# Duplicating the K half of a_k with a third ScalarE evacuation instead of a DMA, with the qk_hi counts rescaled

A Trainium2 kernel in raw Bass, reviewed for correctness before it was run.

## The reference

~~~python
import numpy as np
import jax
import jax.numpy as jnp
def _softmax(x, axis=-1):
    return jax.nn.softmax(x, axis=axis)
def _gelu(x):
    return jax.nn.gelu(x, approximate=True)
def _silu(x):
    return jax.nn.silu(x)
def _sigmoid(x):
    return jax.nn.sigmoid(x)
def _layernorm(x, axis=-1, eps=1e-5):
    m = jnp.mean(x, axis=axis, keepdims=True)
    v = jnp.var(x, axis=axis, keepdims=True)
    return (x - m) / jnp.sqrt(v + eps)
def _scatter_add(tgt, idx, src, axis=0):
    return tgt.at[idx].add(src)
def _segment_sum(src, seg, n):
    return jax.ops.segment_sum(src, seg, n)
kernel_name = 'mk_conv_seq_d1_conv_nchw512_d5b107'
def setup_inputs(seed: int = 0):
    np.random.seed(seed)
    _w = jnp.asarray
    def _rec_inputs():
        import jax
        import jax.numpy as jnp
        _gk = jax.random.key(seed)
        x = 7.22e-05 + 1 * jax.random.normal(jax.random.fold_in(_gk, 1), (16, 512, 32, 32), jnp.float32)
        return x
    x = _rec_inputs()
    def _L0_conv_setup():
        import jax, jax.numpy as jnp
        import numpy as np
        NUM_HEADS = 8
        NUM_GROUPS = 32
        EPS = 1e-05
        def group_norm(x, scale, bias):
            b, c, t = x.shape
            xg = x.reshape(b, NUM_GROUPS, c // NUM_GROUPS, t)
            mean = xg.mean(axis=(2, 3), keepdims=True)
            var = xg.var(axis=(2, 3), keepdims=True)
            xn = ((xg - mean) * jax.lax.rsqrt(var + EPS)).reshape(b, c, t)
            return xn * scale[None, :, None] + bias[None, :, None]
        key = jax.random.key(seed)
        ks = jax.random.split(key, 3)
        b, c, h, w = (16, 512, 32, 32)
        x = jax.random.normal(ks[0], (b, c, h, w), dtype=jnp.float32)
        gn_scale = jnp.ones((c,), jnp.float32)
        gn_bias = jnp.zeros((c,), jnp.float32)
        w_qkv = jax.random.normal(ks[1], (3 * c, c), jnp.float32) * c ** (-0.5)
        b_qkv = jnp.zeros((3 * c,), jnp.float32)
        w_proj = jax.random.normal(ks[2], (c, c), jnp.float32) * c ** (-0.5)
        b_proj = jnp.zeros((c,), jnp.float32)
        return {'x': x, 'gn_scale': gn_scale, 'gn_bias': gn_bias, 'w_qkv': w_qkv, 'b_qkv': b_qkv, 'w_proj': w_proj, 'b_proj': b_proj}
    _L0_conv_all = _L0_conv_setup()
    _L0_conv_in = {k: v for k, v in _L0_conv_all.items() if k in ('gn_scale', 'gn_bias', 'w_qkv', 'b_qkv', 'w_proj', 'b_proj', )}
    del _L0_conv_all
    return {
        "x": x,
        "L0_conv_gn_scale": _L0_conv_in["gn_scale"],
        "L0_conv_gn_bias": _L0_conv_in["gn_bias"],
        "L0_conv_w_qkv": _L0_conv_in["w_qkv"],
        "L0_conv_b_qkv": _L0_conv_in["b_qkv"],
        "L0_conv_w_proj": _L0_conv_in["w_proj"],
        "L0_conv_b_proj": _L0_conv_in["b_proj"],
    }
def reference(x, L0_conv_gn_scale, L0_conv_gn_bias, L0_conv_w_qkv, L0_conv_b_qkv, L0_conv_w_proj, L0_conv_b_proj):
    import jax
    import jax.numpy as jnp
    def _L0_conv_ref(x, gn_scale, gn_bias, w_qkv, b_qkv, w_proj, b_proj):
        import jax, jax.numpy as jnp
        import numpy as np
        NUM_HEADS = 8
        NUM_GROUPS = 32
        EPS = 1e-05
        def group_norm(x, scale, bias):
            b, c, t = x.shape
            xg = x.reshape(b, NUM_GROUPS, c // NUM_GROUPS, t)
            mean = xg.mean(axis=(2, 3), keepdims=True)
            var = xg.var(axis=(2, 3), keepdims=True)
            xn = ((xg - mean) * jax.lax.rsqrt(var + EPS)).reshape(b, c, t)
            return xn * scale[None, :, None] + bias[None, :, None]
        b, c, h, w = x.shape
        t = h * w
        xf = x.reshape(b, c, t)
        xn = group_norm(xf, gn_scale, gn_bias)
        qkv = jnp.einsum('oc,bct->bot', w_qkv, xn) + b_qkv[None, :, None]
        dh = c // NUM_HEADS
        qkv = qkv.reshape(b * NUM_HEADS, 3 * dh, t)
        q, k, v = jnp.split(qkv, 3, axis=1)
        scale = dh ** (-0.25)
        logits = jnp.einsum('bct,bcs->bts', q * scale, k * scale)
        weight = jax.nn.softmax(logits.astype(jnp.float32), axis=-1).astype(logits.dtype)
        attn = jnp.einsum('bts,bcs->bct', weight, v)
        attn = attn.reshape(b, c, t)
        out = jnp.einsum('oc,bct->bot', w_proj, attn) + b_proj[None, :, None]
        return (xf + out).reshape(b, c, h, w)
    def _gn(v, G=32, eps=1e-5):
        B_, C_, H_, W_ = v.shape
        g = v.reshape(B_, G, C_ // G, H_, W_)
        m = jnp.mean(g, axis=(2, 3, 4), keepdims=True)
        s = jnp.var(g, axis=(2, 3, 4), keepdims=True)
        return ((g - m) / jnp.sqrt(s + eps)).reshape(v.shape)
    def _ln_c(v, eps=1e-6):
        m = jnp.mean(v, axis=1, keepdims=True)
        s = jnp.var(v, axis=1, keepdims=True)
        return (v - m) / jnp.sqrt(s + eps)
    def _ln_t(v, eps=1e-5):
        m = jnp.mean(v, axis=-1, keepdims=True)
        s = jnp.var(v, axis=-1, keepdims=True)
        return (v - m) / jnp.sqrt(s + eps)
    def _to_tokens(v):
        B_, C_, H_, W_ = v.shape
        return v.reshape(B_, C_, H_ * W_).transpose(0, 2, 1)
    def _from_tokens(t, like):
        B_, C_, H_, W_ = like.shape
        return t.transpose(0, 2, 1).reshape(B_, C_, H_, W_)
    x = _L0_conv_ref(x, L0_conv_gn_scale, L0_conv_gn_bias, L0_conv_w_qkv, L0_conv_b_qkv, L0_conv_w_proj, L0_conv_b_proj)
    return x
_drawn_inputs = setup_inputs
def setup_inputs(seed=0):
    import zlib
    import numpy as np
    out = dict(_drawn_inputs(seed))
    spreads = {'L0_conv_gn_scale': (1.0, 0.545),
     'L0_conv_gn_bias': (0.0, 0.1),
     'L0_conv_b_qkv': (0.0, 0.1),
     'L0_conv_b_proj': (0.0, 0.1)}
    factors = {}
    for name, (base, spread) in spreads.items():
        noise = np.random.default_rng([zlib.crc32(name.encode()), seed]).standard_normal(out[name].shape)
        drawn = base * np.exp(spread * noise) if base else spread * noise
        out[name] = jnp.asarray(drawn.astype(out[name].dtype))
    for name, factor in factors.items():
        out[name] = (out[name] * factor).astype(out[name].dtype)
    return out
~~~

## The kernel before

This version passed the check below.

Parts that the change does not touch are left out, as marked.

~~~python
from contextlib import ExitStack
import concourse.bass as bass
from concourse import mybir
F32 = mybir.dt.float32
F32R = mybir.dt.float32r
F16 = mybir.dt.float16
ALU = mybir.AluOpType
ACT = mybir.ActivationFunctionType
AX = mybir.AxisListType
B, C, T = 16, 512, 1024
HEADS, DH = 8, 64
GROUPS, EPS = 32, 1e-5
P = 128
KT = C // P
PAIRS = HEADS // 2
ITERS = B * PAIRS
NS = T // P
HALF = 512
QK_SCALE = float(DH) ** -0.25
XN_MAX = 128.0
V_RANGE = 32768.0
P_SHIFT = 4 * 0.6931471805599453
VW = 2 * DH + 2
OT_BANK = 3
PL_ON_DVE = (0, 1, 7)
# ... lines 26 to 86 left out
def attention_block(nc, x_in, gn_scale, gn_bias, w_qkv, b_qkv, w_proj, b_proj,
                    ident_in, group_in, mask_in, out, w_dram):
    ctx = ExitStack()
    def sb(name, shape, dt=F32):
        return ctx.enter_context(nc.sbuf_tensor(name, shape, dt))
    def sem(name):
        return ctx.enter_context(nc.semaphore(name))
    with ctx:
# ... lines 95 to 102 left out
        w_p = sb("w_p", [P, 2 * C], F32R)
        a_q = [sb(f"a_q{x}", [P, T], F32R) for x in range(2)]
        a_k = [sb(f"a_k{x}", [P, T], F32R) for x in range(2)]
        b_q = [sb(f"b_q{x}", [P, T], F32R) for x in range(2)]
        b_k = [sb(f"b_k{x}", [P, T], F32R) for x in range(2)]
# ... lines 108 to 113 left out
        neg_max = sb("neg_max", [P, NS])
        o_low = sb("o_low", [P, 9 * DH])
        o_sum = sb("o_sum", [P, 9 * DH])
        r_sum = sb("r_sum", [P, 9])
        o_n = sb("o_n", [P, NS * P])
        at_h = sb("at_h", [P, T], F32R)
        at_l = sb("at_l", [P, T], F32R)
        acc = sb("acc", [P, KT * T])
        qk_bias = sb("qk_bias", [P, HEADS])
        p_bias = sb("p_bias", [P, PAIRS * KT])
        v_bias = sb("v_bias", [P, PAIRS])
        v_inv = sb("v_inv", [P, PAIRS])
        v_scl = sb("v_scl", [P, PAIRS])
        b_cols = sb("b_cols", [P, 16])
        dots = sb("dots", [P, 16])
        bn = sb("bn", [P, 12])
        mv = sb("mv", [P, 2])
        g_mean = sb("g_mean", [P, 1])
        dev = sb("dev", [P, 1])
        var_in = sb("var_in", [P, 1])
        var_eps = sb("var_eps", [P, 1])
        rstd = sb("rstd", [P, 1])
        minus_half = sb("minus_half", [P, 1])
        p_shift = sb("p_shift", [P, 1])
        one_row = sb("one_row", [P, T // 2])
        logits = ctx.enter_context(nc.psum_tensor("logits", [P, T], F32))
        o_ps = ctx.enter_context(nc.psum_tensor("o_ps", [P, 3 * HALF], F32))
        fill = [ctx.enter_context(nc.psum_tensor(f"fill{k}", [P, HALF], F32)) for k in range(3)]
        const_loaded = sem("const_loaded")
        w_loaded = [sem(f"w_loaded{k}") for k in range(2)]
        const_set = sem("const_set")
        w_scaled = sem("w_scaled")
        w_steps = sem("w_steps")
        wt_hi = sem("wt_hi")
        wt_raw = sem("wt_raw")
        w_stored = [sem(f"w_stored{k}") for k in range(2)]
        fill_ready = sem("fill_ready")
        fill_free = sem("fill_free")
        wqk_in = [sem(f"wqk_in{x}") for x in range(2)]
        wv_in = sem("wv_in")
        wp_in = sem("wp_in")
        xs_in = sem("xs_in")
        acc_in = sem("acc_in")
        acc_out = sem("acc_out")
        dup_k = [sem(f"dup_k{x}") for x in range(2)]
        dup_q = [sem(f"dup_q{x}") for x in range(2)]
        logits_ready = sem("logits_ready")
        pv_done = sem("pv_done")
        exp_done = sem("exp_done")
        ph_done = sem("ph_done")
        pl_dve = sem("pl_dve")
        pl_pool = sem("pl_pool")
        qk_hi = sem("qk_hi")
        vt_hi = sem("vt_hi")
        at_hi = sem("at_hi")
        o_low_done = sem("o_low_done")
        r_done = sem("r_done")
        o_sum_done = sem("o_sum_done")
        o_n_done = sem("o_n_done")
        neg_done = sem("neg_done")
        bn_done = sem("bn_done")
        x_steps = sem("x_steps")
        rstd_done = sem("rstd_done")
        y_done = sem("y_done")
        xn_hi = sem("xn_hi")
        xn_lo = sem("xn_lo")
        raw = [p_f[:, k * HALF:(k + 1) * HALF] for k in range(2)]
        gamma = p_f[:, 2 * HALF:3 * HALF]
        beta = p_f[:, 3 * HALF:4 * HALF]
        scaled = [p_f[:, (4 + k) * HALF:(5 + k) * HALF] for k in range(2)]
        waste = p_f[:, 6 * HALF:7 * HALF]
        wt_f = p_f[:, 7 * HALF:8 * HALF]
        st_h = [at_h[:, k * HALF:(k + 1) * HALF] for k in range(2)]
        st_l = [at_l[:, k * HALF:(k + 1) * HALF] for k in range(2)]
        NQK, NV, NP = HEADS, PAIRS, KT
        NW = NQK + NV + NP
        def w_rows(n):
            if n < NQK:
                r = n * 3 * DH
                return [(w_qkv[r:r + P, :], b_qkv[r:r + P], 0, P)]
            if n < NQK + NV:
                return [(w_qkv[r:r + DH, :], b_qkv[r:r + DH], x * DH, DH)
                        for x in range(2) for r in [(2 * (n - NQK) + x) * 3 * DH + 2 * DH]]
            r = (n - NQK - NV) * P
            return [(w_proj[r:r + P, :], b_proj[r:r + P], 0, P)]
        def w_loads(n):
            return len(w_rows(n))
        set_up = []
        for n in range(NW):
# ... lines 203 to 211 left out
        def for_parts(eng, body):
            for part in parts:
                if part.first == part.last:
                    body(part, part.first)
                else:
                    with eng.Fori(part.first, part.last + 1) as i:
                        body(part, i)
        def wait(eng, s, value):
            if isinstance(value, int) and value <= 0:
                return
# ... lines 222 to 232 left out
        def xn_at(t, batch, j, a, n):
            return t[:, bass.ds((batch % 2) * (KT * T) + j * T + a, n)]
        def wait_low(eng, n, s):
            k, s4 = (n, s - 4) if s >= 4 else (n - 1, s + 4)
            on_dve = s4 in PL_ON_DVE
            same = [t for t in range(NS) if (t in PL_ON_DVE) == on_dve]
            count = k * len(same) + same.index(s4) + 1
            wait(eng, pl_dve if on_dve else pl_pool, count)
        def wait_low_of(eng, n, s):
            on_dve = s in PL_ON_DVE
            same = [t for t in range(NS) if (t in PL_ON_DVE) == on_dve]
            eng.wait_ge(pl_dve if on_dve else pl_pool, n * len(same) + same.index(s) + 1)
        def wait_apart(eng, s, value):
            if isinstance(value, int):
                return wait(eng, s, value)
            value = eng.to_reg(value)
            eng.wait_ge(const_set, 6 + CONST_DVE)
            eng.wait_ge(s, value)
        block = ctx.enter_context(nc.Block())
        @block.sync
        def _(eng):
            eng.dma_start(ident[:, :], ident_in).then_inc(const_loaded, 16)
            eng.dma_start(group_mean[:, :], group_in).then_inc(const_loaded, 16)
            eng.dma_start(own_tile[:, :], mask_in).then_inc(const_loaded, 16)
            eng.dma_start(gamma, gn_scale.rearrange("(a n) -> a n", a=1).to_broadcast([P, C])).then_inc(const_loaded, 16)
            eng.dma_start(beta, gn_bias.rearrange("(a n) -> a n", a=1).to_broadcast([P, C])).then_inc(const_loaded, 16)
            for n in range(NW):
                for _, bias, p0, k in w_rows(n):
                    eng.dma_start(b_cols[p0:p0 + k, n:n + 1], bias.rearrange("(p a) -> p a", a=1))\
                        .then_inc(const_loaded, 16)
            for n in range(NW):
                if n >= 2:
                    eng.wait_ge(fill_ready, number_of["wt", n - 2] + 1)
                for src, _, p0, k in w_rows(n):
                    eng.dma_start(raw[n % 2][p0:p0 + k, :], src).then_inc(w_loaded[n % 2], 16)
                if n == 3:
                    for o in range(KT):
                        eng.dma_start(acc[:, o * T:(o + 1) * T], x_in[0, o * P:(o + 1) * P, :])\
                            .then_inc(acc_in, 16)
                    eng.dma_start(xs[:, :], x_in[0, 0:P, :]).then_inc(xs_in, 16)
            for j in range(1, KT):
                eng.wait_ge(xn_lo, j)
                eng.dma_start(xs[:, :], x_in[0, j * P:(j + 1) * P, :]).then_inc(xs_in, 16)
            for k in range(2):
                eng.wait_ge(w_stored[k], 16 * NW)
            eng.dma_start(w_qk[0][:, :].bitcast(F32), w_dram[0, :, 0, :]).then_inc(wqk_in[0], 16)
            eng.dma_start(w_v[:, :].bitcast(F32), w_dram[0, :, 2, :]).then_inc(wv_in, 16)
            def loads(part, i, closes=False):
                if part.xprep:
                    wait(eng, xn_lo, KT + i)
                    eng.dma_start(xs[:, :], x_in[i // PAIRS + 1, bass.ds((i % PAIRS) * P, P), :])\
                        .then_inc(xs_in, 16)
                if part.tail:
                    wait(eng, at_hi, 2 * (i - 1) + 1)
                    eng.dma_start(w_p[:, :].bitcast(F32), w_dram[(i - 1) % PAIRS, :, 3, :]).then_inc(wp_in, 16)
                if i_max(part) < ITERS - 1:
                    wait(eng, qk_hi, 4 * (2 * i + 1) + 4)
                    eng.dma_start(w_qk[1][:, :].bitcast(F32), w_dram[(i + 1) % PAIRS, :, 1, :]).then_inc(wqk_in[1], 16)
                if i_max(part) < ITERS - 2:
                    wait(eng, qk_hi, 4 * (2 * i + 2) + 4)
                    eng.dma_start(w_qk[0][:, :].bitcast(F32), w_dram[(i + 2) % PAIRS, :, 0, :]).then_inc(wqk_in[0], 16)
                    wait(eng, vt_hi, 2 * (i + 1) + 1)
                    eng.dma_start(w_v[:, :].bitcast(F32), w_dram[(i + 2) % PAIRS, :, 2, :]).then_inc(wv_in, 16)
                if closes:
                    finish_batch(part, i)
            def i_max(part):
                return part.last
            def finish_batch(part, i):
                b = i // PAIRS
                for o in range(KT):
                    u = ("proj", 2 * o + 1)
                    eng.wait_ge(fill_free, part.number(i, u, 0 if o < 2 else 1) + 1)
                    eng.dma_start(out[b - 1, o * P:(o + 1) * P, :], acc[:, o * T:(o + 1) * T])\
                        .then_inc(acc_out, 16)
                for o in range(KT):
                    eng.wait_ge(acc_out, 16 * KT * b)
                    eng.dma_start(acc[:, o * T:(o + 1) * T], x_in[b, o * P:(o + 1) * P, :])\
                        .then_inc(acc_in, 16)
            main = parts[2]
            for part in parts:
                if part is main:
                    with eng.Fori(0, B - 2) as b:
                        with eng.Fori(0, PAIRS - 1) as r:
                            loads(main, b * PAIRS + r + 1)
                        loads(main, b * PAIRS + PAIRS, closes=True)
                    with eng.Fori(0, PAIRS - 1) as r:
                        loads(main, r + (main.last - PAIRS + 2))
                else:
                    loads(part, part.first, closes=part.first == ITERS - PAIRS)
            eng.wait_ge(at_hi, 2 * (ITERS - 1) + 1)
            eng.dma_start(w_p[:, :].bitcast(F32), w_dram[PAIRS - 1, :, 3, :]).then_inc(wp_in, 16)
            for o in range(KT):
                eng.wait_ge(fill_free, epilogue + 2 + 2 * o + 2)
                eng.dma_start(out[B - 1, o * P:(o + 1) * P, :], acc[:, o * T:(o + 1) * T])\
                    .then_inc(acc_out, 16)
            eng.wait_ge(acc_out, 16 * KT * B)
        @block.gpsimd
        def _(eng):
            eng.memset(minus_half[:, :], -0.5).then_inc(const_set, 1)
            eng.memset(p_shift[:, :], P_SHIFT).then_inc(const_set, 1)
            eng.memset(one_row[:, :], 1.0).then_inc(const_set, 1)
            for x in range(2):
                eng.memset(v_t[x][:, :], 1.0).then_inc(const_set, 1)
            eng.memset(p_bias[:, :], 0.0).then_inc(const_set, 1)
            def inverse_std(n, number):
                eng.wait_ge(fill_free, number + 1)
                wait(eng, y_done, n)
                eng.tensor_tensor(rstd[:, :], var_eps[:, :], minus_half[:, :], ALU.pow)\
                    .then_inc(rstd_done, 1)
# ... lines 342 to 350 left out
            def low_parts(i, x, s):
                g = (2 * i + x) * NS + s
                eng.wait_ge(ph_done, g + 1)
                wait(eng, pv_done, g - 3)
                r = (s % 4) * T
                eng.tensor_tensor(p_l[:, r:r + T], p_f[:, r:r + T], p_h[:, r:r + T], ALU.subtract)\
# ... lines 357 to 370 left out
        def _(eng):
            eng.wait_ge(const_set, 6 + CONST_DVE)
            for n in range(NW):
# ... lines 374 to 382 left out
                else:
# ... lines 384 to 392 left out
                    a.then_inc(wt_hi, 1)
                wait(eng, wt_hi, n + 1)
                wait(eng, fill_free, u + 1)
                for part, st in enumerate((st_h, st_l)):
                    if n < NQK:
                        dst = w_dram[n // 2, :, n % 2, part * C:(part + 1) * C]
                        src = st[n % 2].bitcast(F32)
                    elif n < NQK + NV:
                        dst = w_dram[n - NQK, :, 2, part * C:(part + 1) * C]
                        src = st[n % 2].bitcast(F32)
                    else:
                        c = part * C + (n - NQK - NV) * P
                        dst = w_dram[:, :, 3, c:c + P].rearrange("k p c -> p k c")
                        src = st[n % 2].bitcast(F32).rearrange("p (k c) -> p k c", k=KT)
                    eng.dma_start(dst, src).then_inc(w_stored[n % 2], 16)
            def norm_tile(n, batch, j):
                wait_apart(eng, y_done, n + 1)
                eng.activation(xn_at(xn_h, batch, j, 0, T), xs[:, :], ACT.Copy).then_inc(xn_hi, 1)
            for j in range(KT):
                norm_tile(j, 0, j)
            def body(part, i):
                att = part.first >= 0
                for x in part.steps:
                    y = 1 - x
                    n = 2 * i + x
                    for s in range(NS):
                        g = n * NS + s
                        r = (s % 4) * T
                        if att:
                            eng.wait_ge(logits_ready, g + 1)
                            wait(eng, exp_done, g - 3)
                            wait(eng, ph_done, g - 3)
                            wait_low(eng, n, s)
                            eng.activation(p_f[:, r:r + T], logits[:, :], ACT.Exp, bias=p_shift[:, :])\
                                .then_inc(exp_done, 1)
                        if s == 1 and (att and not (x == 0 and part.first == 0)):
                            eng.wait_ge(pv_done, n * NS)
                            wait(eng, o_sum_done, n - 1)
                            eng.wait_ge(r_done, n)
                            eng.activation(nine(o_low), o_tiles(DH + 1, 2 * DH + 1), ACT.Copy)\
                                .then_inc(o_low_done, 1)
                        if att:
                            eng.wait_ge(exp_done, g + 1)
                            wait(eng, pv_done, g - 3)
                            eng.activation(p_h[:, r:r + T], p_f[:, r:r + T], ACT.Copy).then_inc(ph_done, 1)
                        for u in part.slots[x][s]:
                            ps = fill[part.bank(u, x)]
                            if u[0] in ("qk", "vt", "ot"):
                                wait_apart(eng, fill_ready, part.number(i, u, x) + 1)
                            if u[0] == "qk":
                                h, c = u[1], u[2] * HALF
                                head = (n + 1) % HEADS
                                for dst, lo, hi in ((a_q[h], 0, DH), (a_k[h], DH, P)):
                                    eng.activation(dst[lo:hi, c:c + HALF], ps[lo:hi, :], ACT.Identity,
                                                   bias=qk_bias[lo:hi, bass.ds(head, 1)])\
                                        .then_inc(qk_hi, 1)
                            elif u[0] == "vt":
                                eng.activation(v_cols(u[1], 0, DH),
                                               ps[:, :].rearrange("p (s d) -> p s d", s=NS), ACT.Copy)\
                                    .then_inc(vt_hi, 1)
                            elif u[0] == "ot":
                                c = u[1] * HALF
                                eng.activation(at_h[:, c:c + HALF], ps[:, :], ACT.Copy).then_inc(at_hi, 1)
                        if s == 1 and part.slots[x][1] and ("qk", y, 1) in part.slots[x][1]:
                            eng.wait_ge(qk_hi, 4 * (n + 1) + 4)
                            eng.dma_start(a_k[y][0:DH, :].bitcast(F32), a_k[y][DH:P, :].bitcast(F32)).then_inc(dup_k[y], 16)
                            eng.dma_start(b_q[y][0:DH, :].bitcast(F32), a_q[y][0:DH, :].bitcast(F32)).then_inc(dup_q[y], 16)
                        if x == 0 and s == 5 and part.xprep:
                            norm_tile(i + KT, i // PAIRS + 1, i % PAIRS)
            for_parts(eng, body)
            last = 2 * ITERS
            eng.wait_ge(pv_done, last * NS)
            eng.wait_ge(o_sum_done, last - 1)
            eng.wait_ge(r_done, last)
            eng.activation(nine(o_low), o_tiles(DH + 1, 2 * DH + 1), ACT.Copy).then_inc(o_low_done, 1)
            for h in range(2):
                u = epilogue + h
                eng.wait_ge(fill_ready, u + 1)
                eng.activation(at_h[:, h * HALF:(h + 1) * HALF], fill[u % 3][:, :], ACT.Copy)\
                    .then_inc(at_hi, 1)
        @block.vector
        def _(eng):
            eng.memset(o_ps[:, :], 1.0).then_inc(const_set, 1)
            eng.wait_ge(const_set, 6 + 1)
            for x in range(2):
                for u in range(2):
                    eng.tensor_copy(b_k[x][DH:DH + NS, u * HALF:(u + 1) * HALF], one_row[DH:DH + NS, :])\
                        .then_inc(const_set, 1)
            eng.wait_ge(const_loaded, 16 * (5 + NW + NV))
            count = 0
            def step(a):
                nonlocal count
                count += 1
                a.then_inc(w_steps, 1)
                eng.wait_ge(w_steps, count)
            seen = [0, 0]
            for n in range(NW):
                w = raw[n % 2]
                seen[n % 2] += 16 * w_loads(n)
                eng.wait_ge(w_loaded[n % 2], seen[n % 2])
                if n < NQK + NV:
                    if n >= 2:
                        eng.wait_ge(fill_ready, number_of["wt", n - 2] + 1)
                    step(eng.tensor_tensor_reduce(out=waste, in0=w, in1=beta, scale=1.0, scalar=0.0,
                                                  op0=ALU.mult, op1=ALU.add, accum_out=dots[:, n:n + 1]))
                    m = eng.tensor_tensor(scaled[n % 2], w, gamma, ALU.mult)
                    if n < NQK:
                        m.then_inc(w_scaled, 1)
                        step(eng.tensor_scalar(qk_bias[:, n:n + 1], dots[:, n:n + 1], b_cols[:, n:n + 1],
                                               QK_SCALE, ALU.add, ALU.mult))
                    else:
# ... lines 504 to 562 left out
                stats(j)
                mean_unit(j, number_of["mean", j], number_of["mean", j] % 3)
                var_unit(j, number_of["var", j], number_of["var", j] % 3)
                normalise(j)
            def low_parts(n, s):
                g = n * NS + s
                eng.wait_ge(ph_done, g + 1)
                wait(eng, pv_done, g - 3)
                r = (s % 4) * T
                eng.tensor_tensor(p_l[:, r:r + T], p_f[:, r:r + T], p_h[:, r:r + T], ALU.subtract)\
                    .then_inc(pl_dve, 1)
            def output(n):
                eng.wait_ge(pv_done, (n + 1) * NS)
                wait(eng, o_n_done, n)
                eng.reciprocal(r_sum[:, :].rearrange("p (g t a) -> p g t a", g=3, a=1),
                               o_tiles(DH, DH + 1)).then_inc(r_done, 1)
                eng.wait_ge(o_low_done, n + 1)
                eng.tensor_tensor(nine(o_sum), o_tiles(0, DH), nine(o_low), ALU.add)\
                    .then_inc(o_sum_done, 1)
            def normed(n, x):
                eng.wait_ge(o_sum_done, n + 1)
                eng.wait_ge(r_done, n + 1)
                dst = o_n[:, :].rearrange("p (t c) -> p t c", t=NS)[:, :, x * DH:(x + 1) * DH]
                src = o_sum[:, 0:NS * DH].rearrange("p (t d) -> p t d", t=NS)
                rs = r_sum[:, 0:NS].rearrange("p (t a) -> p t a", a=1).to_broadcast([P, NS, DH])
                eng.tensor_tensor(dst, src, rs, ALU.mult).then_inc(o_n_done, 1)
            def attention_sum(u, number, bank, part, i, b):
                o, h = u[1] // 2, u[1] % 2
                eng.wait_ge(fill_ready, number + 1)
                if u[1] == 0:
                    eng.wait_ge(acc_in, 16 * KT * (b + 1))
                c = o * T + h * HALF
                p = (i - 1) % PAIRS
                eng.scalar_tensor_tensor(acc[:, c:c + HALF], fill[bank][:, :],
                                         p_bias[:, bass.ds(p * KT + o, 1)], acc[:, c:c + HALF],
                                         ALU.add, ALU.add).then_inc(fill_free, 1)
            def unit(part, i, x, u):
                n = 2 * i + x
                number, bank = part.number(i, u, x), part.bank(u, x)
                ps = fill[bank]
                if u[0] == "qk":
                    h, half = u[1], u[2]
                    c = half * HALF
                    head = (n + 1) % HEADS
                    eng.wait_ge(qk_hi, 4 * (n + 1) + 2 * half + 1)
                    eng.scalar_tensor_tensor(a_q[h][DH:P, c:c + HALF], ps[0:DH, :],
                                             qk_bias[0:DH, bass.ds(head, 1)],
                                             a_q[h][0:DH, c:c + HALF].bitcast(F32), ALU.add, ALU.subtract)
                    eng.wait_ge(qk_hi, 4 * (n + 1) + 2 * half + 2)
                    eng.scalar_tensor_tensor(b_k[h][0:DH, c:c + HALF], ps[DH:P, :],
                                             qk_bias[DH:P, bass.ds(head, 1)],
                                             a_k[h][DH:P, c:c + HALF].bitcast(F32), ALU.add, ALU.subtract)\
                        .then_inc(fill_free, 1)
                elif u[0] == "max":
                    _, h, tt, half = u
                    eng.wait_ge(fill_ready, number + 1)
                    if (tt, half) == (0, 0):
                        wait(eng, neg_done, n + 1)
                    eng.tensor_reduce(row_max[:, 2 * tt + half:2 * tt + half + 1], ps[:, :], AX.X, ALU.max)\
                        .then_inc(fill_free, 1)
                    if (tt, half) == (NS - 1, 1):
                        eng.wait_ge(fill_free, number + 1)
                        eng.tensor_reduce(neg_max[:, :], row_max[:, :].rearrange("p (t h) -> p t h", h=2),
                                          AX.X, ALU.max, negate=True).then_inc(neg_done, 1)
                elif u[0] == "m":
                    h = u[1]
                    eng.wait_ge(fill_ready, number + 1)
                    src = ps[0:NS, 0:P].rearrange("j (a c) -> j a c", a=1).to_broadcast([NS, NS, P])
                    eng.tensor_tensor(b_q[h][DH:DH + NS, :].rearrange("j (a c) -> j a c", a=NS), src,
                                      own_tile[:, :].rearrange("j (a c) -> j a c", a=NS), ALU.mult)\
                        .then_inc(fill_free, 1)
                elif u[0] == "v":
                    eng.wait_ge(fill_ready, number + 1)
                    eng.tensor_copy(v_f[:, u[1] * HALF:(u[1] + 1) * HALF], ps[:, :]).then_inc(fill_free, 1)
                elif u[0] == "vt":
                    h = u[1]
                    eng.wait_ge(vt_hi, n + 2 if x == 0 else n + 2)
                    eng.tensor_tensor(v_cols(h, DH + 1, 2 * DH + 1),
                                      ps[:, :].rearrange("p (s d) -> p s d", s=NS),
                                      v_cols(h, 0, DH), ALU.subtract).then_inc(fill_free, 1)
                elif u[0] == "ot":
                    c = u[1] * HALF
                    eng.wait_ge(at_hi, 2 * (i - 1) + u[1] + 1)
                    eng.tensor_tensor(at_l[:, c:c + HALF], ps[:, :], at_h[:, c:c + HALF].bitcast(F32),
                                      ALU.subtract).then_inc(fill_free, 1)
                elif u[0] == "proj":
                    attention_sum(u, number, bank, part, i, (i - 1) // PAIRS)
                elif u[0] == "mean":
                    mean_unit(i + KT, number, bank)
                elif u[0] == "var":
                    var_unit(i + KT, number, bank)
            def body(part, i):
                att = part.first >= 0
# ... lines 656 to 687 left out
        def _(eng):
            def bank_free(number):
                wait(eng, fill_free, number - 2)
            eng.wait_ge(const_loaded, 16 * (5 + NW + NV))
            eng.wait_ge(const_set, 6 + CONST_DVE)
# ... lines 693 to 725 left out
            for j in range(KT):
                mean_unit(j, number_of["mean", j], number_of["mean", j] % 3)
                var_unit(j, number_of["var", j], number_of["var", j] % 3)
            def project(ps, w, batch, half, third):
                products = [(k, wp, xp) for k in range(KT) for wp, xp in ((0, xn_h), (0, xn_l), (1, xn_h))]
                n = len(products)
                for m in range(third * n // 3, (third + 1) * n // 3):
                    k, wp, xp = products[m]
                    c = wp * C + k * P
                    a = eng.matmul(ps[:, :], w[:, c:c + P], xn_at(xp, batch, k, half * HALF, HALF),
                                   start=m == 0, stop=m == n - 1)
                return a
            def out_product(u, bank):
                o, h = u[1] // 2, u[1] % 2
                c = h * HALF
                for m, (wp, ap) in enumerate(((0, at_h), (0, at_l), (1, at_h))):
                    a = eng.matmul(fill[bank][:, :], w_p[:, wp * C + o * P:wp * C + (o + 1) * P],
                                   ap[:, c:c + HALF], start=m == 0, stop=m == 2)
                a.then_inc(fill_ready, 1)
            def turn_output(u, bank):
                for k in range(4):
                    tt = 4 * u[1] + k
                    a = eng.transpose(fill[bank][:, k * P:(k + 1) * P], o_n[:, tt * P:(tt + 1) * P],
                                      ident[:, :])
                a.then_inc(fill_ready, 1)
            def unit(part, i, x, u):
                number, bank = part.number(i, u, x), part.bank(u, x)
                n = 2 * i + x
                ps = fill[bank]
                if u[0] == "mean":
                    return mean_unit(i + KT, number, bank)
                if u[0] == "var":
                    return var_unit(i + KT, number, bank)
                after = {("vt", 0): ("v", 1), ("max", u[1], 0, 0): ("qk", u[1], 1),
                         ("proj", 0): ("ot", 1)}.get(u)
                due = part.index[u, x] - 2
                if after is not None:
                    due = max(due, part.index[after, x] + 1)
                (wait_apart if u[0] == "vt" else wait)(eng, fill_free, part.start(i) + due)
                if u[0] == "vt":
                    h = u[1]
                    r = h * DH
                    for s in range(NS):
                        a = eng.transpose(ps[:, s * DH:(s + 1) * DH], v_f[r:r + DH, s * P:(s + 1) * P],
                                          ident[r:r + DH, r:r + DH])
                    a.then_inc(fill_ready, 1)
                elif u[0] == "max":
                    _, y, tt, half = u
                    if (tt, half) == (0, 0):
                        eng.wait_ge(dup_k[y], 16 * (i + x + 1))
                    eng.matmul(ps[:, :], a_q[y][:, tt * P:(tt + 1) * P],
                               a_k[y][:, half * HALF:(half + 1) * HALF], start=True, stop=True)\
                        .then_inc(fill_ready, 1)
                elif u[0] == "m":
                    eng.wait_ge(neg_done, n + 2)
                    eng.transpose(ps[0:NS, 0:P], neg_max[:, :], ident[:, :]).then_inc(fill_ready, 1)
                elif u[0] == "ot":
                    if u[1] == 0:
                        eng.wait_ge(o_n_done, 2 * i)
                    turn_output(u, bank)
                elif u[0] == "proj":
                    if u[1] == 0:
                        eng.wait_ge(wp_in, 16 * i)
                    out_product(u, bank)
            def pieces_of(units):
                out = [(u, None) for u in units]
                for k, u in enumerate(units):
                    if u[0] in ("qk", "v"):
                        out[k] = (u, 2)
                        out.insert(max(0, k - 1), (u, 1))
                        out.insert(max(0, k - 2), (u, 0))
                        break
                return out
            def piece(part, i, x, u, third):
                if third is None:
                    unit(part, i, x, u)
                    return
                ps = fill[part.bank(u, x)]
                if u[0] == "qk":
                    w, pair, half, loaded = w_qk[u[1]], i + x, u[2], wqk_in[u[1]]
                else:
                    w, pair, half, loaded = w_v, i + 1, u[1], wv_in
                if third == 0:
                    wait(eng, fill_free, part.start(i) + part.index[u, x] - 2)
                    if half == 0:
                        eng.wait_ge(loaded, 16 * (pair + 1))
                        if u[:2] == ("qk", 0):
                            eng.wait_ge(xn_lo, KT * (pair // PAIRS) + KT)
                a = project(ps, w, pair // PAIRS, half, third)
                if third == 2:
                    a.then_inc(fill_ready, 1)
            def scores(part, i, x, s):
                n = 2 * i + x
                g = n * NS + s
                if s == 0:
# ... lines 821 to 824 left out
                    eng.wait_ge(dup_q[x], 16 * (i + 1))
                wait(eng, exp_done, g)
                for h in range(2):
                    c = h * HALF
                    eng.matmul(logits[:, c:c + HALF], a_k[x][:, s * P:(s + 1) * P], a_q[x][:, c:c + HALF],
                               start=True, stop=False)
                    a = eng.matmul(logits[:, c:c + HALF], b_k[x][0:DH + NS, s * P:(s + 1) * P],
                                   b_q[x][0:DH + NS, c:c + HALF], start=False, stop=True)
                a.then_inc(logits_ready, 1)
            def values(n, x, s, first, end):
                g = n * NS + s
                if first == 0:
                    if s == 0:
                        wait(eng, o_sum_done, n)
                    wait_low_of(eng, n, s)
                r = (s % 4) * T
# ... lines 841 to 891 left out
CONST_DVE = 1 + 4
_LOADS = [1] * HEADS + [2] * PAIRS + [1] * KT
W_SEEN = [16 * sum(_LOADS[m] for m in range(n % 2, n + 1, 2)) for n in range(len(_LOADS))]
W_STEPS = 2 * HEADS + 6 * PAIRS - 0
def kernel(x, L0_conv_gn_scale, L0_conv_gn_bias, L0_conv_w_qkv, L0_conv_b_qkv, L0_conv_w_proj,
# ... lines 897 to 918 left out
    args = [nc.dram_tensor(k, a.shape, F32, kind="ExternalInput").ap() for k, a in arrays.items()]
    out = nc.dram_tensor("out", (B, C, T), F32, kind="ExternalOutput").ap()
    w_dram = nc.dram_tensor("w_dram", (PAIRS, P, 4, 2 * C), F32, kind="Internal").ap()
# ... lines 922 to 925 left out
~~~

## The change

Each head needs its rounded K rows in both partition halves of `a_k`, so that one 128-row matmul can take Q-high and Q-low against the same K. Until now ScalarE wrote K to partitions 64–127 and a DMA copied it down to partitions 0–63. The change has ScalarE evacuate the K half of the PSUM bank a second time, straight into `a_k[h][0:DH]`, which removes the DMA latency and the `dup_k` semaphores. `qk_hi` now rises by three per half and six per head, and every wait on it is rescaled.

~~~diff
--- before.py
+++ after.py
@@ -154,9 +154,8 @@
         wp_in = sem("wp_in")
         xs_in = sem("xs_in")
         acc_in = sem("acc_in")
         acc_out = sem("acc_out")
-        dup_k = [sem(f"dup_k{x}") for x in range(2)]
         dup_q = [sem(f"dup_q{x}") for x in range(2)]
         logits_ready = sem("logits_ready")
         pv_done = sem("pv_done")
         exp_done = sem("exp_done")
@@ -285,12 +284,12 @@
                 if part.tail:
                     wait(eng, at_hi, 2 * (i - 1) + 1)
                     eng.dma_start(w_p[:, :].bitcast(F32), w_dram[(i - 1) % PAIRS, :, 3, :]).then_inc(wp_in, 16)
                 if i_max(part) < ITERS - 1:
-                    wait(eng, qk_hi, 4 * (2 * i + 1) + 4)
+                    wait(eng, qk_hi, 6 * (2 * i + 1) + 6)
                     eng.dma_start(w_qk[1][:, :].bitcast(F32), w_dram[(i + 1) % PAIRS, :, 1, :]).then_inc(wqk_in[1], 16)
                 if i_max(part) < ITERS - 2:
-                    wait(eng, qk_hi, 4 * (2 * i + 2) + 4)
+                    wait(eng, qk_hi, 6 * (2 * i + 2) + 6)
                     eng.dma_start(w_qk[0][:, :].bitcast(F32), w_dram[(i + 2) % PAIRS, :, 0, :]).then_inc(wqk_in[0], 16)
                     wait(eng, vt_hi, 2 * (i + 1) + 1)
                     eng.dma_start(w_v[:, :].bitcast(F32), w_dram[(i + 2) % PAIRS, :, 2, :]).then_inc(wv_in, 16)
                 if closes:
@@ -441,11 +440,12 @@
                                 wait_apart(eng, fill_ready, part.number(i, u, x) + 1)
                             if u[0] == "qk":
                                 h, c = u[1], u[2] * HALF
                                 head = (n + 1) % HEADS
-                                for dst, lo, hi in ((a_q[h], 0, DH), (a_k[h], DH, P)):
-                                    eng.activation(dst[lo:hi, c:c + HALF], ps[lo:hi, :], ACT.Identity,
-                                                   bias=qk_bias[lo:hi, bass.ds(head, 1)])\
+                                for dst, to, lo in ((a_q[h], 0, 0), (a_k[h], DH, DH), (a_k[h], 0, DH)):
+                                    eng.activation(dst[to:to + DH, c:c + HALF], ps[lo:lo + DH, :],
+                                                   ACT.Identity,
+                                                   bias=qk_bias[lo:lo + DH, bass.ds(head, 1)])\
                                         .then_inc(qk_hi, 1)
                             elif u[0] == "vt":
                                 eng.activation(v_cols(u[1], 0, DH),
                                                ps[:, :].rearrange("p (s d) -> p s d", s=NS), ACT.Copy)\
@@ -453,10 +453,9 @@
                             elif u[0] == "ot":
                                 c = u[1] * HALF
                                 eng.activation(at_h[:, c:c + HALF], ps[:, :], ACT.Copy).then_inc(at_hi, 1)
                         if s == 1 and part.slots[x][1] and ("qk", y, 1) in part.slots[x][1]:
-                            eng.wait_ge(qk_hi, 4 * (n + 1) + 4)
-                            eng.dma_start(a_k[y][0:DH, :].bitcast(F32), a_k[y][DH:P, :].bitcast(F32)).then_inc(dup_k[y], 16)
+                            eng.wait_ge(qk_hi, 6 * (n + 1) + 6)
                             eng.dma_start(b_q[y][0:DH, :].bitcast(F32), a_q[y][0:DH, :].bitcast(F32)).then_inc(dup_q[y], 16)
                         if x == 0 and s == 5 and part.xprep:
                             norm_tile(i + KT, i // PAIRS + 1, i % PAIRS)
             for_parts(eng, body)
@@ -603,13 +602,13 @@
                 if u[0] == "qk":
                     h, half = u[1], u[2]
                     c = half * HALF
                     head = (n + 1) % HEADS
-                    eng.wait_ge(qk_hi, 4 * (n + 1) + 2 * half + 1)
+                    eng.wait_ge(qk_hi, 6 * (n + 1) + 3 * half + 1)
                     eng.scalar_tensor_tensor(a_q[h][DH:P, c:c + HALF], ps[0:DH, :],
                                              qk_bias[0:DH, bass.ds(head, 1)],
                                              a_q[h][0:DH, c:c + HALF].bitcast(F32), ALU.add, ALU.subtract)
-                    eng.wait_ge(qk_hi, 4 * (n + 1) + 2 * half + 2)
+                    eng.wait_ge(qk_hi, 6 * (n + 1) + 3 * half + 2)
                     eng.scalar_tensor_tensor(b_k[h][0:DH, c:c + HALF], ps[DH:P, :],
                                              qk_bias[DH:P, bass.ds(head, 1)],
                                              a_k[h][DH:P, c:c + HALF].bitcast(F32), ALU.add, ALU.subtract)\
                         .then_inc(fill_free, 1)
@@ -771,9 +770,9 @@
                     a.then_inc(fill_ready, 1)
                 elif u[0] == "max":
                     _, y, tt, half = u
                     if (tt, half) == (0, 0):
-                        eng.wait_ge(dup_k[y], 16 * (i + x + 1))
+                        eng.wait_ge(qk_hi, 6 * (n + 1) + 6)
                     eng.matmul(ps[:, :], a_q[y][:, tt * P:(tt + 1) * P],
                                a_k[y][:, half * HALF:(half + 1) * HALF], start=True, stop=True)\
                         .then_inc(fill_ready, 1)
                 elif u[0] == "m":
~~~

## The check

The check is the build for the chip, then a run in the instruction-level simulator with its race detector on. The run must end, and the outputs must be finite and agree with the reference within bounds. The ways it can end:

A. it passes
B. a data race: two accesses to the same memory (SBUF, PSUM or DRAM) that nothing orders, a PSUM bank conflict among them
C. a semaphore race: a wait that different increments can meet, or an increment or clear that is not ordered with a wait and can change what the wait sees
D. deadlock or hang: instructions wait on each other for ever, whether the build finds the cycle, the simulator stops, or the run times out
E. NaN or inf turns up in an output or on the way
F. wrong values: finite, but they differ from the reference by more than the check allows
G. a read of memory that was never written or still holds another tile's data, or an access out of bounds
H. the build refuses the kernel: no space, an operand or instruction that the hardware rules do not allow, or a check of the builder such as low-precision accumulation
I. the chip stops the program with an error

## The review, before the run

**Counts.** Head n+1 now gives `qk_hi` six increments, so it ends at 6(n+1)+6. The sync waits `6 * (2 * i + 1) + 6` and `6 * (2 * i + 2) + 6` match heads 2i+1 and 2i+2. In the prologue n = -1 and the max unit waits for 6, which is head 0 complete. Only ScalarE increments `qk_hi`, in program order, so no other engine's increment can meet a wait. No visible use of `dup_k` remains. Safe.

**a_k[h][0:DH], RAW.** The first max unit on TensorE waits `qk_hi, 6 * (n + 1) + 6`. That covers both third activations, and `scores` for that head comes later on the same engine. Safe.

**a_k[h][0:DH], WAR.** The last readers are the previous same-parity head's score matmuls. ScalarE starts only after `fill_ready` of the new projection, which TensorE issues after them. The other two destinations already rely on this order. Safe.

**Values, dtype and partitions.** Input and bias both start at partition 64 and the output at 0. VectorE already makes the same shift for `b_k[h][0:DH]`. The output is F32R, with the same function and bias as the upper copy, so the two halves agree. Numerics are unchanged.

**Deadlock.** TensorE's new wait needs less than the old one, which required the same activations plus a DMA. No new cycle appears.

**The fill bank, ScalarE against VectorE.** This is the place that deserves the least trust. ScalarE now reads one bank three times: `ps[0:64]`, `ps[64:128]`, `ps[64:128]`. VectorE's second instruction also reads `ps[DH:P, :]`, and it waits only for `6 * (n + 1) + 3 * half + 2`, the second activation. Nothing makes it wait for the third.

For head 0, half 0, the increments are 1, 2, 3. VectorE passes at 2, exactly when ScalarE begins the third read. Both then stream 512 columns of partitions 64–127 of one bank. At roughly 0.57 µs for the activation and 0.66 µs for the VectorE op, the overlap is real and not only formal.

The Trainium skill's PSUM page states that two engines on one bank and quadrant collide even when both only read, and that colliding reads return wrong data. In the old code VectorE's first read (quadrants 0–1) could overlap ScalarE's second (quadrants 2–3), which is legal. Its second read followed the last activation.

The kernel respects this rule elsewhere. Before the `o_low` copy ScalarE waits `eng.wait_ge(r_done, n)` although it never uses `r_sum`. The visible purpose is to keep its `o_ps` read off VectorE's reciprocal read.

**The fill bank, ScalarE against TensorE.** VectorE's second instruction carries `.then_inc(fill_free, 1)`, so the bank is released without the third activation being finished. TensorE writes the bank again three units later, after `fill_free` reaches `index - 2`.

For half 1, the `after` entry suggests that the first max unit comes within the next two units. Its `qk_hi` wait would then cover the reuse.

For half 0 it depends on the slot lists, which are not shown. If two units stand between the halves, `("qk", y, 1)` itself reuses the bank. Its first third waits only for `fill_free`, leaving a PSUM write against a ScalarE read. Either way the release no longer covers every reader.

**Repair.** VectorE's second wait should be `+ 3 * half + 3`, which closes both holes. Alternatively, the third activation could be ordered with the release some other way.

The main doubt is whether the detector reports two reads of one bank and quadrant. The `r_done` wait suggests that it does.

Chances: A 19%, B 71%, C 2%, D 2%, E 1%, F 2%, G 0%, H 2%, I 1%.

Forecast: B.

## The result

The version failed with a data race.

~~~text
PsumBankConflict: PSUM bank conflict (core 0): DVE READ(fill1) and the earlier Activation READ(fill1) both use PSUM bank 6, partitions 64-95, and nothing orders them: the earlier instruction is Activation instruction #71 and engine DVE is only synchronized with Activation instructions through #70. Two engines may not access one 2048-byte PSUM bank within the same 32-partition quadrant at the same time, reads included and whether or not their bytes overlap (here partitions 64-127 on Activation and 64-127 on DVE): the bank is one single-ported RAM per partition and the hardware does not arbitrate. On trn2 the NEFF runs to completion and NRT reports TRAINIUM_NC_ERROR_TYPE_PSUM_COLLISION (NRT_EXEC_COMPLETED_WITH_ERR, code 1004), a colliding read can return corrupted data and a colliding Activation or DVE write is mostly dropped; measured for every pairing of a PE write, an Activation read or write and a DVE read or write in one block, clean across quadrants and across banks. Order the two with a semaphore wait, or put them on different banks. (neuron-cc's scheduler fences such pairs, in a pass concourse does not run; Tile serializes the accesses to each PSUM bank.)
Prior Instruction I-922 : ACT Activation out=[dt.float32r@a_k0_set:[[1024, 64], [1, 512]]] in=[dt.float32@fill1_set+32768:[[512, 64], [1, 512]], dt.float32@qk_bias_set+512:[[8, 64], [1, 1]], 1, 0] func=ActivationFunctionType.Identity  update:S[qk_hi]++1
Current Instruction I-2342 : DVE TensorScalarPtr wait:S[qk_hi]>=2 out=[dt.float32r@b_k0_set:[[1024, 64], [1, 512]]] in=[dt.float32@fill1_set+32768:[[512, 64], [1, 512]], dt.float32@qk_bias_set+512:[[8, 64], [1, 1]], dt.float32@a_k0_set+65536:[[1024, 64], [1, 512]]] op0=AluOpType.add reverse0=False op1=AluOpType.subtract reverse1=False apply_transpose=False is_tensor_scalar_addr=False is_scalar_tensor_tensor=True is_tensor_tensor_scan=False negate_second_output=False  update:S[fill_free]++1
~~~

## The repair

A later version passed the same check. Against the failing version:

~~~diff
--- before.py
+++ after.py
@@ -601,19 +601,19 @@
                 ps = fill[bank]
                 if u[0] == "qk":
                     h, half = u[1], u[2]
                     c = half * HALF
                     head = (n + 1) % HEADS
                     eng.wait_ge(qk_hi, 6 * (n + 1) + 3 * half + 1)
                     eng.scalar_tensor_tensor(a_q[h][DH:P, c:c + HALF], ps[0:DH, :],
                                              qk_bias[0:DH, bass.ds(head, 1)],
                                              a_q[h][0:DH, c:c + HALF].bitcast(F32), ALU.add, ALU.subtract)
-                    eng.wait_ge(qk_hi, 6 * (n + 1) + 3 * half + 2)
+                    eng.wait_ge(qk_hi, 6 * (n + 1) + 3 * half + 3)
                     eng.scalar_tensor_tensor(b_k[h][0:DH, c:c + HALF], ps[DH:P, :],
                                              qk_bias[DH:P, bass.ds(head, 1)],
                                              a_k[h][DH:P, c:c + HALF].bitcast(F32), ALU.add, ALU.subtract)\
                         .then_inc(fill_free, 1)
                 elif u[0] == "max":
                     _, h, tt, half = u
                     eng.wait_ge(fill_ready, number + 1)
                     if (tt, half) == (0, 0):
                         wait(eng, neg_done, n + 1)
~~~

## Why

**The fault.** ScalarE now evacuates each qk bank with three activations:

`for dst, to, lo in ((a_q[h], 0, 0), (a_k[h], DH, DH), (a_k[h], 0, DH)):`

The second and third both read `ps[lo:lo + DH, :]` with `lo` equal to 64, so partitions 64–127 of the bank are read twice. VectorE's second instruction for the same unit reads `ps[DH:P, :]`, the same partitions. It waits on

`eng.wait_ge(qk_hi, 6 * (n + 1) + 3 * half + 2)`

Before the change there were two activations per half, and `4 * (n + 1) + 2 * half + 2` was the count of the last one. The new offset of 2 still names the second activation, which is no longer the last.

**The arithmetic.** The message shows `wait:S[qk_hi]>=2`. That value comes only from 6(n+1) = 0 and half = 0, that is n = -1, head 0, first half. The three activations raise `qk_hi` to 1, 2 and 3. VectorE may start at 2, while the third still reads.

The operands agree:
- The prior instruction writes `a_k0_set` at offset 0 from `fill1_set+32768`. With 512 elements per partition that is partition 64, so this is the third activation.
- The current one reads the same `fill1_set+32768`, takes `a_k0_set+65536` (partition 64 at 1024 per row) and writes `b_k0_set`. It is the second `scalar_tensor_tensor`.

"only synchronized with Activation instructions through #70" fits: #70 is the second activation and #71 the third. Bank 6 is `fill1`, after two banks of `logits`, three of `o_ps` and `fill0`.

The SBUF data of this pair is in order. VectorE reads `a_k[h][DH:P]`, which the second activation wrote and its increment announced. The reported conflict lies only in two engines reading one bank and quadrant with nothing ordering them.

**The repair.** One line changes: the offset becomes `+ 3 * half + 3`. For head 0, half 0, VectorE now waits for 3, and for half 1 it waits for 6, each time the third activation. The increment sits on the activation itself, so it marks completion. This is a real ordering and not a silenced check.

The same line also makes the bank's release cover every reader. The VectorE instruction carries `.then_inc(fill_free, 1)`, and after the repair that increment follows the third read.

**What has nothing to do with it.** The first VectorE wait, `+ 3 * half + 1`, is the same in both versions. It may let a read of partitions 0–63 run beside ScalarE's reads of 64–127. Those are different quadrants, and the repaired version passed with it. The removal of `dup_k`, the six-per-head counts in the sync loads, the `dup_q` copy and TensorE's `6 * (n + 1) + 6` also stand unchanged in the passing version.

**What is not settled.** The failing run shows the read against read conflict first. Whether TensorE could have rewritten a bank under the third read, through the early `fill_free`, depends on the unit order. No message shows it. Leaving the offset at 2 and issuing the K-low activation from another bank or at another place is not run.

## On a chip

The fault is a hazard on the chip too: the Trainium skill's PSUM page reports a ScalarE read and a VectorE read of one bank and 32-partition quadrant raising `PSUM_COLLISION` on trn2, with the run ending in status 1004 and colliding readers mostly getting wrong data. Harm needs the two reads to overlap in time, which the code allows; this kernel was not run on a chip.

## The review in hindsight

The review forecast the right letter and named the right pair of instructions. The deciding step was to list every reader of the fill bank after the change and compare VectorE's wait with the number of activations: "Nothing makes it wait for the third." It then worked head 0, half 0 as 1, 2, 3, which is the case the tool reported, and its proposed repair is the one that passed.

One detail is loose. "VectorE passes at 2, exactly when ScalarE begins the third read" leaves out VectorE's own first instruction, which starts at count 1. By the review's own figures of 0.57 and 0.66 µs, the second VectorE read would start about 0.1 µs into the third activation. The overlap remains, so the conclusion is unaffected.

The doubt about two reads was reasonable to raise. Before the run the review leaned on the `r_done` wait before the `o_low` copy, which is suggestive only; the tool's message settled it. The skill page's rule that reads against reads collide was the firmer ground, though it speaks of the chip and not of the detector.

## What to carry to other kernels

When one more instruction is added to a group of readers of a PSUM bank, find each wait that meant "after the last of the group" and move it to the new last member; rescaling the per-unit factor alone leaves the offset on an earlier one. Count reads as accesses: two engines reading one bank in the same 32-partition quadrant need an order even though no data depends on it. Check too that the increment that releases the bank follows every reader, the added one included.
